# Hand-over from attention to FFN: last router logits, top-k choice and softmax table load moved earlier; one tensor-engine warm-up dropped

A Trainium2 kernel in raw Bass, reviewed for correctness before it was run.

## The reference

~~~python
import numpy as np
import jax
import jax.numpy as jnp
def _softmax(x, axis=-1):
    return jax.nn.softmax(x, axis=axis)
def _gelu(x):
    return jax.nn.gelu(x, approximate=True)
def _silu(x):
    return jax.nn.silu(x)
def _sigmoid(x):
    return jax.nn.sigmoid(x)
def _layernorm(x, axis=-1, eps=1e-05):
    m = jnp.mean(x, axis=axis, keepdims=True)
    v = jnp.var(x, axis=axis, keepdims=True)
    return (x - m) / jnp.sqrt(v + eps)
def _scatter_add(tgt, idx, src, axis=0):
    return tgt.at[idx].add(src)
def _segment_sum(src, seg, n):
    return jax.ops.segment_sum(src, seg, n)
kernel_name = 'mk_xattn_ffn_d1_seqx_r8_3afa29'
def setup_inputs(seed: int=0):
    np.random.seed(seed)
    _w = jnp.asarray
    def _rec_inputs():
        import jax
        import jax.numpy as jnp
        _rk = jax.random.key(seed)
        x = -0.000125 + 0.9999 * jax.random.normal(jax.random.fold_in(_rk, 1), (4, 256, 256), jnp.float32)
        _lenS = 256 - jax.random.randint(jax.random.fold_in(_rk, 7), (4,), 0, max(1, 256 // 4) + 1, jnp.int32)
        _lenS2 = 256 - jax.random.randint(jax.random.fold_in(_rk, 8), (4,), 0, max(1, 256 // 4) + 1, jnp.int32)
        itok_BxS_13_99985 = jax.random.randint(jax.random.fold_in(_rk, 11), (4, 256), 13, 99986, jnp.int32)
        _ctx_2048P = jax.random.normal(jax.random.fold_in(_rk, 12), (4, 16, 256), jnp.float32)
        _ctx_2048c = jax.random.dirichlet(jax.random.fold_in(_rk, 512), 0.3 * jnp.ones((16,), jnp.float32), (4, 256))
        _ctx_2048t = jnp.einsum('bsk,bkd->bsd', _ctx_2048c, _ctx_2048P)
        _ctx_2048t = _ctx_2048t * jax.lax.rsqrt(jnp.mean(jnp.square(_ctx_2048t)) + 1e-12) * 0.953939
        ctx_2048 = 6.82029e-06 + 0.0200006 * (_ctx_2048t + 0.3 * jax.random.normal(jax.random.fold_in(_rk, 612), (4, 256, 256), jnp.float32))
        return (x, itok_BxS_13_99985, ctx_2048)
    x, itok_BxS_13_99985, ctx_2048 = _rec_inputs()
    def _L0_xattn_setup():
        import jax, jax.numpy as jnp
        import numpy as np
        B, S, D = (4, 512, 256)
        E = 4
        F = 1024 // E
        VOCAB = 12500
        key = jax.random.key(seed)
        k1, k2, k3, k4, k5 = jax.random.split(key, 5)
        hidden_states = jax.random.normal(k1, (B, S, D), dtype=jnp.float32)
        token_ids = jax.random.randint(k2, (B, S), 0, VOCAB, dtype=jnp.int64)
        Wg = jax.random.normal(k3, (E, F, D), dtype=jnp.float32) * 0.02
        Wu = jax.random.normal(k4, (E, F, D), dtype=jnp.float32) * 0.02
        Wd = jax.random.normal(k5, (E, D, F), dtype=jnp.float32) * 0.02
        return {'hidden_states': hidden_states, 'token_ids': token_ids, 'Wg': Wg, 'Wu': Wu, 'Wd': Wd}
    _L0_xattn_all = _L0_xattn_setup()
    _L0_xattn_in = {k: v for k, v in _L0_xattn_all.items() if k in ()}
    del _L0_xattn_all
    def _L0_ffn_setup():
        import jax, jax.numpy as jnp
        import numpy as np
        B, S, DIM = (2, 256, 256)
        E, K = (8, 2)
        H = DIM * 4 // 3
        key = jax.random.key(seed)
        ks = jax.random.split(key, 8)
        s = 0.02
        x = jax.random.normal(ks[0], (B, S, DIM), dtype=jnp.float32)
        sw1 = jax.random.normal(ks[1], (H, DIM), dtype=jnp.float32) * s
        sw2 = jax.random.normal(ks[2], (DIM, H), dtype=jnp.float32) * s
        sw3 = jax.random.normal(ks[3], (H, DIM), dtype=jnp.float32) * s
        ew1 = jax.random.normal(ks[4], (E, H, DIM), dtype=jnp.float32) * s
        ew2 = jax.random.normal(ks[5], (E, DIM, H), dtype=jnp.float32) * s
        ew3 = jax.random.normal(ks[6], (E, H, DIM), dtype=jnp.float32) * s
        wr = jax.random.normal(ks[7], (E, DIM), dtype=jnp.float32) * s
        return {'x': x, 'sw1': sw1, 'sw2': sw2, 'sw3': sw3, 'ew1': ew1, 'ew2': ew2, 'ew3': ew3, 'wr': wr}
    _L0_ffn_all = _L0_ffn_setup()
    _L0_ffn_in = {k: v for k, v in _L0_ffn_all.items() if k in ('sw1', 'sw2', 'sw3', 'ew1', 'ew2', 'ew3', 'wr')}
    del _L0_ffn_all
    return {'x': x, 'itok_BxS_13_99985': itok_BxS_13_99985, 'ctx_2048': ctx_2048, 'L0_ffn_sw1': _L0_ffn_in['sw1'], 'L0_ffn_sw2': _L0_ffn_in['sw2'], 'L0_ffn_sw3': _L0_ffn_in['sw3'], 'L0_ffn_ew1': _L0_ffn_in['ew1'], 'L0_ffn_ew2': _L0_ffn_in['ew2'], 'L0_ffn_ew3': _L0_ffn_in['ew3'], 'L0_ffn_wr': _L0_ffn_in['wr']}
def reference(x, itok_BxS_13_99985, ctx_2048, L0_ffn_sw1, L0_ffn_sw2, L0_ffn_sw3, L0_ffn_ew1, L0_ffn_ew2, L0_ffn_ew3, L0_ffn_wr):
    import jax
    import jax.numpy as jnp
    def _L0_xattn_ref(hidden_states, token_ids, Wg, Wu, Wd):
        import jax, jax.numpy as jnp
        import numpy as np
        B, S, D = (4, 512, 256)
        E = 4
        F = 1024 // E
        VOCAB = 12500
        tokens_per_expert = VOCAB // E
        tid = jnp.clip(token_ids, 0, VOCAB - 1)
        expert_ids = jnp.minimum(tid // tokens_per_expert, E - 1)
        out = jnp.zeros_like(hidden_states)
        for e in range(E):
            g = jax.nn.silu(jnp.einsum('bsd,fd->bsf', hidden_states, Wg[e]))
            u = jnp.einsum('bsd,fd->bsf', hidden_states, Wu[e])
            y = jnp.einsum('bsf,df->bsd', g * u, Wd[e])
            out = jnp.where((expert_ids == e)[..., None], y, out)
        return out
    def _L0_ffn_ref(x, sw1, sw2, sw3, ew1, ew2, ew3, wr):
        import jax, jax.numpy as jnp
        import numpy as np
        B, S, DIM = (2, 256, 256)
        E, K = (8, 2)
        H = DIM * 4 // 3
        shared = jax.nn.silu(x @ sw1.T) * (x @ sw3.T) @ sw2.T
        logits = x @ wr.T
        probs = jax.nn.softmax(logits, axis=-1)
        top_p, top_i = jax.lax.top_k(probs, K)
        top_p = top_p / jnp.sum(top_p, axis=-1, keepdims=True)
        gates = jnp.sum(jax.nn.one_hot(top_i, E, dtype=x.dtype) * top_p[..., None], axis=-2)
        u = jnp.einsum('bsd,ehd->bseh', x, ew1)
        v = jnp.einsum('bsd,ehd->bseh', x, ew3)
        h = jax.nn.silu(u) * v
        eo = jnp.einsum('bseh,edh->bsed', h, ew2)
        return shared + jnp.einsum('bsed,bse->bsd', eo, gates)
    x = x + _L0_xattn_ref(_layernorm(x, axis=-1), itok_BxS_13_99985, ctx_2048, ctx_2048, ctx_2048)
    x = x + _L0_ffn_ref(_layernorm(x, axis=-1), L0_ffn_sw1, L0_ffn_sw2, L0_ffn_sw3, L0_ffn_ew1, L0_ffn_ew2, L0_ffn_ew3, L0_ffn_wr)
    return x
_drawn_inputs = setup_inputs
def setup_inputs(seed=0):
    import zlib
    import numpy as np
    out = dict(_drawn_inputs(seed))
    spreads = {}
    factors = {'L0_ffn_ew1': 4.108,
     'L0_ffn_ew2': 4.084,
     'L0_ffn_ew3': 4.066,
     'L0_ffn_wr': 4.71,
     'L0_ffn_sw1': 3.857,
     'L0_ffn_sw2': 3.371,
     'L0_ffn_sw3': 3.369}
    for name, (base, spread) in spreads.items():
        noise = np.random.default_rng([zlib.crc32(name.encode()), seed]).standard_normal(out[name].shape)
        drawn = base * np.exp(spread * noise) if base else spread * noise
        out[name] = jnp.asarray(drawn.astype(out[name].dtype))
    for name, factor in factors.items():
        out[name] = (out[name] * factor).astype(out[name].dtype)
    return out
~~~

## The kernel before

This version passed the check below.

Parts that the change does not touch are left out, as marked.

~~~python
from collections import namedtuple
from contextlib import ExitStack
import concourse.bass as bass
from concourse import mybir
P = 128
T = 1024
D = 256
KD = D // P
TT = T // P
CE = 4
VOCAB = 12500
VSTEP = VOCAB // CE
E = 8
TOPK = 2
H = D * 4 // 3
HP = H + H % 2
NHC = -(-H // P)
HC = [min(c * P, H - P) for c in range(NHC)]
LAST = H - (NHC - 1) * P
RT = (TOPK * T + E * (P - 1)) // P
NT = TT + RT
WARM = {-1: 32, 0: 16, 1: 26, TT + 1: 8}
WARM_FFN = (20, 10)
NX = 3
EPS = 1e-5
U1 = 2 * HP
UNITS = KD + 1
UNIT_AT = [u * U1 for u in range(UNITS)] + [KD * U1 + NHC * D]
BIG = 3.0e38
fp32 = mybir.dt.float32
f32r = mybir.dt.float32r
bf16 = mybir.dt.bfloat16
i32 = mybir.dt.int32
u32 = mybir.dt.uint32
ALU = mybir.AluOpType
ACT = mybir.ActivationFunctionType
AX = mybir.AxisListType.X
Tile = namedtuple("Tile", "n p before")
def tile(g, c):
    return Tile(g * 2 + c, c % 2, g + c // 2)
def build(nc, x_d, ids_d, ctx_d, w13_d, w2_d, wr_d, out_d):
    es = ExitStack()
    with es:
        def sb(name, shape, dt=fp32):
            return es.enter_context(nc.sbuf_tensor(name, shape, dt))
        def sem(name):
            return es.enter_context(nc.semaphore(name))
        x2_dram = nc.dram_tensor("x2_rows", (T, D), fp32).ap()
        h2T_dram = nc.dram_tensor("h2_transposed_rows", (T, D), fp32).ap()
        h2_dram = nc.dram_tensor("h2_rows", (T, D), fp32).ap()
# ... lines 51 to 78 left out
        var = sb("var", [P, 2, 2])
        warm = sb("warm", [P, 1])
        N_CONST = 9
        C = TOPK * TT
        ids = sb("ids", [P, TT], i32)
        idf = sb("idf", [P, TT])
        ge = sb("ge", [P, CE + 1, TT])
        mine = sb("mine", [P, TT, CE])
        iota = sb("iota", [P, P])
        part = sb("part", [P, 1])
        spare = sb("spare", [P, 1])
        nspare = sb("nspare", [P, 1])
# ... lines 91 to 95 left out
        ones8 = sb("ones8", [P, E])
        lg = sb("lg", [P, TT, E])
        top8 = sb("top8", [P, TT, E])
        top8_at = sb("top8_at", [P, TT, E], u32)
        chosen = sb("chosen", [P, TOPK, TT])
        oh = sb("oh", [P, TOPK, TT, E])
# ... lines 102 to 139 left out
        ps = es.enter_context(nc.psum_tensor("ps", [P, 8, 512], fp32))
        ps_in = ps[:, 0, :]
        ps_up = [ps[:, 1:3, :], ps[:, 3:5, :]]
        ps_y4 = ps[:, 3:5, :]
        ps_hid = ps[:, 5, :]
        ps_y = ps[:, 6, :]
        ps_r = ps[:, 7, :]
        inv_tok = ps[:, 7, 128:128 + 2 * RT].rearrange("p (v r) -> p v r", v=2)
        inv_gate = ps[:, 7, 256:256 + 3 * RT].rearrange("p (v r) -> p v r", v=3)
        s_ctx = [sem(f"ctx_loaded{e}") for e in range(CE)]
        s_wr, s_ids = sem("wr_loaded"), sem("ids_loaded")
        s_ctxhi, s_ctxlo = sem("ctx_hi_done"), sem("ctx_lo_done")
        s_ones, s_iota = sem("ones_made"), sem("iota_made")
        s_const, s_eye = sem("constants"), sem("matrices_made")
        s_unit = [sem(f"unit_loaded{u}") for u in range(UNITS)]
        s_uhi, s_ulo = sem("unit_hi_done"), sem("unit_lo_done")
        s_idf, s_ge, s_mine = sem("idf"), sem("ge"), sem("mine")
        s_x = [sem("x_loaded0"), sem("x_loaded1")]
        s_xres = [sem(f"x_residual_loaded{b}") for b in range(NX)]
        s_var1, s_var2 = sem("var1"), sem("var2")
        s_pick0, s_pickp, s_x2p = sem("picked0"), sem("picked_part"), sem("x2_part")
        s_st1, s_mv1, s_rs, s_n1 = sem("stats1"), sem("mv1"), sem("rstd"), sem("normed1")
        s_A1, s_hi1, s_lo1 = sem("in_transposed1"), sem("inT_hi1"), sem("inT_lo1")
        s_B1, s_pick, s_silu1, s_hid1 = sem("up1"), sem("picked"), sem("silu1"), sem("hid1")
        s_C1, s_hhi1, s_hlo1 = sem("hid_transposed1"), sem("hidT_hi1"), sem("hidT_lo1")
        s_D1, s_acc1, s_x2 = sem("down1"), sem("x2_partial"), sem("x2_ready")
        s_st2, s_mv2, s_h2 = sem("stats2"), sem("mv2"), sem("h2_ready")
        s_E1, s_h2T, s_F1, s_lg = sem("h2_transposed"), sem("h2T_copied"), sem("logits"), sem("logits_copied")
        s_x2st = [sem(f"x2_stored{b}") for b in range(NX)]
        s_h2st = [sem("h2_stored0"), sem("h2_stored1")]
        s_h2Tst = sem("h2T_stored")
        s_rows = [sem("h2T_loaded0"), sem("h2T_loaded1")]
        s_res = [sem("residual_loaded0"), sem("residual_loaded1")]
        s_gath = [sem("rows_gathered0"), sem("rows_gathered1")]
        s_A, s_hi, s_lo = sem("routed_in_transposed"), sem("inT_hi_done"), sem("inT_lo_done")
        s_B, s_silu, s_hid = sem("up_done"), sem("silu_done"), sem("hid_done")
        s_C, s_hhi, s_hlo = sem("hid_transposed"), sem("hidT_hi_done"), sem("hidT_lo_done")
        s_D, s_y = sem("down_done"), sem("y_ready")
        s_init = [sem("sums_started0"), sem("sums_started1")]
        s_spare = sem("spare_rows_written")
        s_added = sem("sum_added")
        s_dv = sem("vector_routing_step")
        s_pl = sem("gpsimd_routing_step")
        s_taken, s_rank, s_te = sem("taken"), sem("ranked"), sem("tile_experts")
        s_max8, s_at8 = sem("top8"), sem("top8_at")
        s_sm, s_exp = sem("softmax_shifted"), sem("softmax_exp")
        s_lof, s_place1h_first = sem("places_known"), sem("place_onehots_first")
# ... lines 187 to 190 left out
        def unit(u, part_, e):
            return part_[0][:, e, u * U1:(u + 1) * U1] if u < KD else part_[1][:, e, :]
        def peeled(i):
            def at(k):
                n = i + k
                return Tile(n, n % 2, n // 2) if 0 <= n < NT else None
            return at
        def shared(j):
            return isinstance(j.n, int) and j.n < TT
        def in_T(j):
            return rows[:, j.p, :] if shared(j) else ps_in[:, 0:D]
        def inputs_next(at):
            j = at(1)
            return j if j is not None and not (shared(j) and j.n > 2) else None
        def inputs_ahead(at):
            j = at(2)
            return j if j is not None and shared(j) and j.n > 2 else None
        def h2T_of(t):
            return h2T[:, :] if t < TT - 1 else picked[:, :]
        def store_results(eng, t):
            eng.wait_ge(s_h2, t + 1)
            eng.dma_start(h2_dram[bass.ts(t, P), :], h2[:, t % 2, :]).then_inc(s_h2st[t % 2], 16)
            eng.dma_start(x2_dram[bass.ts(t, P), :], x2[:, t % NX, :]).then_inc(s_x2st[t % NX], 16)
        def pipeline(eng, first, lo, hi, end, count, step):
            def alone(i):
                step(lambda k: Tile(i + k, (i + k) % 2, (i + k) // 2) if 0 <= i + k < count else None)
            for i in range(first, lo):
                alone(i)
            if hi > lo:
                with eng.Fori(lo // 2, hi // 2) as g:
                    for c in (0, 1):
                        step(lambda k: tile(g, c + k))
            for i in range(hi, end):
                alone(i)
        HI, LO = (w13_hi, w2_hi), (w13_lo, w2_lo)
# ... lines 226 to 293 left out
        def _(pool):
            pool.memset(ones[:, :], 1.0).then_inc(s_ones, 1)
            one = dict(allow_small_or_imprecise_dtypes=True)
            pool.iota(iota[:, :], [[1, P]], base=0, channel_multiplier=0, **one).then_inc(s_iota, 1)
            pool.iota(part[:, :], [[1, 1]], base=0, channel_multiplier=1, **one).then_inc(s_iota, 1)
            pool.memset(minus_half[:, :], -0.5).then_inc(s_const, 1)
            pool.memset(ones8[:, :], 1.0).then_inc(s_const, 1)
# ... lines 301 to 363 left out
            def gate_lists():
                pool.wait_ge(s_tokens, 1)
                for v, of in enumerate((gpart[:, 0, :], gpart[:, 1, :], grest[:, 1, :])):
                    pool.tensor_tensor(gates3[:, :, v, :], tile1h, of.unsqueeze(2).to_broadcast([P, C, RT]),
                                       ALU.mult).then_inc(s_gates3, 1)
            pool.wait_ge(s_slots, 2)
            for r in range(-2, RT + 3):
                if r == 0:
                    gate_lists()
                if r + 2 < RT:
                    n = r + 2
                    if n < 2:
                        pool.wait_ge(s_lo, n + TT - 1)
                    else:
                        pool.wait_ge(s_A, n - 1)
                    pool.indirect_dma_start(out=rows[:, n % 2, :], out_offset=None, in_=h2_dram,
                                            in_offset=bass.IndirectOffsetOnAxis(ap=src[:, n:n + 1], axis=0),
                                            ).then_inc(s_gath[n % 2], 16)
                if r - 3 >= 0:
                    n = r - 3
                    pool.wait_ge(s_y, n + TT + 1)
                    if n == 0:
                        pool.wait_ge(s_spare, 16)
                        for p in (0, 1):
                            pool.wait_ge(s_init[p], 16 * (TT // 2))
                    else:
                        pool.wait_ge(s_added, n * 16)
                    pool.indirect_dma_start(out=out_d, in_=y_sb[:, n % 2, :], in_offset=None,
# ... lines 392 to 394 left out
        def _(act):
# ... lines 396 to 402 left out
            act.wait_ge(s_iota, 2)
            act.activation(warm[:, :], part[:, :], ACT.Silu)
            raw = stage[:, 0:KD * CE * D].rearrange("p (k n) -> p k n", k=KD)
            def ctx_high(e):
# ... lines 407 to 411 left out
            def silu_of(j):
                act.wait_ge(s_B, j.n + 1)
                if not (isinstance(j.n, int) and j.n == 0):
                    act.wait_ge(s_hid, j.n)
                act.activation(silu[:, :], ps_up[j.p][:, 0, 0:HP], ACT.Silu).then_inc(s_silu, 1)
            def input_high(j):
                if j is not None:
                    if shared(j):
                        act.wait_ge(s_rows[j.p], 16 * (j.before + 1))
                    else:
                        act.wait_ge(s_A, j.n - TT + 1)
                    act.activation(inT_hi[:, j.p, :], in_T(j), ACT.Copy).then_inc(s_hi, 1)
            def hidden_high(at):
                if j := at(-1):
                    act.wait_ge(s_C, j.n + 1)
                    act.activation(hidT_hi[:, j.p, :], ps_hid[:, 0:NHC * P], ACT.Copy).then_inc(s_hhi, 1)
            def ffn(at, input_first=False):
                if input_first:
                    input_high(inputs_next(at))
                if j := at(0):
                    silu_of(j)
                if not input_first:
                    input_high(inputs_next(at))
                hidden_high(at)
                input_high(inputs_ahead(at))
            def silu_last(at):
                hidden_high(at)
                silu_of(at(0))
                input_high(inputs_ahead(at))
            for i in range(-1, TT + 3):
                a, b, c, e = i + 1, i, i - 1, i - 3
                if 0 <= c < TT:
                    act.wait_ge(s_C1, c + 1)
                    act.activation(hidT_hi[:, c % 2, 0:D], ps_hid[:, 0:D], ACT.Copy).then_inc(s_hhi1, 1)
                if i == TT + 1:
                    ffn(peeled(0))
                if 0 <= e < TT - 1:
                    store_results(act, e)
                if 0 <= i - 1 <= E:
                    high(i * UNITS - 1)
                if 0 <= b < TT:
                    act.wait_ge(s_B1, b + 1)
                    if b:
                        act.wait_ge(s_hid1, b)
                    act.activation(picked[:, :], ps_up[0][:, 0, 0:D], ACT.Copy,
                                   scale=mine[:, b, 0:1]).then_inc(s_pick0, 1)
                if 0 <= a < TT:
                    act.wait_ge(s_A1, a + 1)
# ... lines 460 to 465 left out
                if a == TT:
                    ffn(peeled(-1))
                if 0 <= e < TT:
                    act.wait_ge(s_E1, e + 1)
                    if 0 < e < TT - 1:
                        act.wait_ge(s_F1, e)
                        act.wait_ge(s_h2Tst, 16 * e)
                    act.activation(h2T_of(e), ps_y[:, 0:D], ACT.Copy).then_inc(s_h2T, 1)
                if 0 <= i <= E:
                    high(i * UNITS)
                if 0 <= b < TT:
                    act.wait_ge(s_pick, b + 1)
                    act.activation(silu[:, 0:D], picked[:, :], ACT.Silu).then_inc(s_silu1, 1)
                if 0 <= i <= E:
                    for u in range(1, UNITS - 1):
                        high(i * UNITS + u)
                if NX <= i < TT:
                    act.wait_ge(s_x2st[i % NX], 16 * (i // NX))
                    act.dma_start(x2[:, i % NX, :], x_d[bass.ts(i, P), :]).then_inc(s_xres[i % NX], 16)
            ffn(peeled(1), input_first=True)
            act.wait_ge(s_sm, 1)
            act.activation(sm[:, :, :], sm[:, :, :], ACT.Exp).then_inc(s_exp, 1)
            silu_last(peeled(2))
            pipeline(act, 3, TT, NT - 1, NT + 1, NT, ffn)
        @block.vector
        def _(dve):
            steps = [0]
            def link(ins):
                steps[0] += 1
                ins.then_inc(s_dv, 1)
                dve.wait_ge(s_dv, steps[0])
            def stats1(n):
                p = n % 2
                dve.wait_ge(s_x[p], 16 * (n // 2 + 1))
                dve.bn_stats(stats[:, p, :], rows[:, p, :]).then_inc(s_st1, 1)
# ... lines 501 to 507 left out
            def stats_h2(n):
                p = n % 2
                dve.wait_ge(s_x2, n + 1)
                dve.bn_stats(stats2[:, p, :], x2[:, n % NX, :]).then_inc(s_st2, 1)
                yield
# ... lines 513 to 538 left out
            dve.wait_ge(s_iota, 2)
            link(dve.tensor_scalar(ident[:, :], iota[:, :], part[:, 0:1], None, ALU.is_equal))
            dve.tensor_scalar(below[:, :], iota[:, :], part[:, 0:1], None, ALU.is_gt).then_inc(s_eye, 1)
            in_turn(stats1(0))
            dve.wait_ge(s_ids, 16)
            link(dve.tensor_copy(idf[:, :], ids[:, :]))
            for e in range(1, CE):
                last = dve.tensor_scalar(ge[:, e, :], idf[:, :], float(e * VSTEP), None, ALU.is_ge)
            link(last)
            mt = mine[:, :, :].rearrange("p t e -> p e t")
            dve.tensor_scalar(mt[:, 0, :], ge[:, 1, :], -1.0, 1.0, ALU.mult, ALU.add)
            dve.tensor_tensor(mt[:, 1:CE - 1, :], ge[:, 1:CE - 1, :], ge[:, 2:CE, :], ALU.subtract)
            dve.tensor_copy(mt[:, CE - 1, :], ge[:, CE - 1, :]).then_inc(s_mine, 1)
            norm1(0)
            def ctx_low(e):
# ... lines 554 to 558 left out
            for e in range(CE // 2):
                ctx_low(e)
            dve.wait_ge(s_mine, 1)
            def pick(out, src4, n, start, done_part, done):
                for e in range(start, CE):
                    at_ = src4[:, e // 2, (e % 2) * D:(e % 2 + 1) * D]
                    dve.scalar_tensor_tensor(out, at_, mine[:, n, e:e + 1], out, ALU.mult, ALU.add)\
                       .then_inc(done if e == CE - 1 else done_part, 1)
                    yield
                    if e < CE - 1:
                        dve.wait_ge(done_part, n * (CE - 1 - start) + e - start + 1)
            def down(n):
                dve.wait_ge(s_D1, n + 1)
                dve.wait_ge(s_xres[n % NX], 16 * (n // NX + 1))
                return pick(x2[:, n % NX, :], ps_y4, n, 0, s_x2p, s_x2)
            def input_low(j):
                if j is not None:
                    dve.wait_ge(s_hi, j.n + 1)
                    dve.tensor_tensor(inT_lo[:, j.p, :], in_T(j), inT_hi[:, j.p, :].bitcast(fp32),
                                      ALU.subtract).then_inc(s_lo, 1)
            def ffn(at, before_hid=None, after_hid=None):
                input_low(inputs_next(at))
                if j := at(-1):
                    dve.wait_ge(s_hhi, j.n + 1)
                    dve.tensor_tensor(hidT_lo[:, j.p, :], ps_hid[:, 0:NHC * P], hidT_hi[:, j.p, :].bitcast(fp32),
                                      ALU.subtract).then_inc(s_hlo, 1)
                if before_hid is not None:
                    before_hid()
                if j := at(0):
                    dve.wait_ge(s_silu, j.n + 1)
                    dve.tensor_tensor(hid[:, j.p, 0:HP], silu[:, :], ps_up[j.p][:, 1, 0:HP], ALU.mult).then_inc(s_hid, 1)
                if after_hid is not None:
                    after_hid()
                input_low(inputs_ahead(at))
                if j := at(-2):
                    dve.wait_ge(s_D, j.n + 1)
                    if shared(j):
                        dve.wait_ge(s_res[j.p], 16 * (j.before + 1))
                        if j.n >= 2:
                            dve.wait_ge(s_init[j.p], 16 * j.before)
                        dve.tensor_tensor(y_sb[:, j.p, :], ps_y[:, 0:D], x2[:, j.p, :], ALU.add).then_inc(s_y, 1)
                    else:
                        r = j.n - TT
                        if isinstance(r, int) and r < 2:
                            dve.wait_ge(s_init[j.p], 16 * (TT // 2))
                        else:
                            dve.wait_ge(s_added, 16 * (r - 1))
                        dve.tensor_scalar(y_sb[:, j.p, :], ps_y[:, 0:D], sgate[:, bass.ds(r, 1)], None,
                                          ALU.mult).then_inc(s_y, 1)
            for i in range(-1, TT + 6):
                a, b, c, d, n = i + 1, i, i - 1, i - 2, i + 2
                if 0 <= i - 6 < TT:
                    dve.wait_ge(s_max8, i - 5)
                    dve.max_index(top8_at[:, i - 6, :], top8[:, i - 6, :], lg[:, i - 6, :]).then_inc(s_at8, 1)
                if 0 <= i - 5 < TT:
                    dve.wait_ge(s_lg, i - 4)
                    dve.max(top8[:, i - 5, :], lg[:, i - 5, :]).then_inc(s_max8, 1)
                def hidden_low():
                    dve.wait_ge(s_hhi1, c + 1)
                    dve.tensor_tensor(hidT_lo[:, c % 2, 0:D], ps_hid[:, 0:D], hidT_hi[:, c % 2, 0:D].bitcast(fp32),
                                      ALU.subtract).then_inc(s_hlo1, 1)
                if 0 <= c < TT - 1:
                    hidden_low()
                in_turn(down(d) if 0 <= d < TT else (), stats1(n) if 2 <= n < TT and i >= 0 else ())
                if c == TT - 1:
                    hidden_low()
                if i == TT + 1:
                    ffn(peeled(0))
                if 0 <= b < TT:
                    dve.wait_ge(s_pick0, b + 1)
                in_turn(pick(picked[:, :], ps_up[0], b, 1, s_pickp, s_pick) if 0 <= b < TT else (),
                        stats_h2(d) if 0 <= d < TT else ())
                if 0 <= a < TT:
                    dve.wait_ge(s_hi1, a + 1)
                    dve.tensor_tensor(inT_lo[:, a % 2, :], ps_in[:, 0:D], inT_hi[:, a % 2, :].bitcast(fp32),
                                      ALU.subtract).then_inc(s_lo1, 1)
                if a == TT:
                    ffn(peeled(-1))
                if i == -1:
                    for e in range(CE // 2, CE):
                        ctx_low(e)
                    in_turn(stats1(1))
                if 0 <= b < TT:
                    dve.wait_ge(s_silu1, b + 1)
                    dve.tensor_tensor(hid[:, b % 2, 0:D], silu[:, 0:D], picked[:, :], ALU.mult).then_inc(s_hid1, 1)
                if 0 <= d < TT:
                    norm_h2(d)
                if 0 <= n < TT:
                    norm1(n)
                if 0 <= i - 4 < TT:
                    def logits():
                        dve.wait_ge(s_F1, i - 3)
                        dve.tensor_copy(lg[:, i - 4, :], ps_r[:, 0:E]).then_inc(s_lg, 1)
                    if i == TT + 3:
                        ffn(peeled(1), after_hid=logits)
                    else:
                        logits()
            def wide(x, shape):
                return x.to_broadcast(shape)
            def all_e(x):
                return x.unsqueeze(2).to_broadcast([P, TT, E])
            def over_t(x):
                return x.unsqueeze(1).to_broadcast([P, TT, E])
            def choose():
                dve.wait_ge(s_const, N_CONST)
                dve.wait_ge(s_at8, TT)
                link(dve.tensor_copy(chosen[:, :, :], top8_at[:, :, 0:TOPK].rearrange("p t k -> p k t")))
                link(dve.tensor_tensor(oh[:, :, :, :].rearrange("p k t e -> p (k t) e"),
                                       chosen[:, :, :].rearrange("p k t -> p (k t)").unsqueeze(2).to_broadcast([P, C, E]),
                                       iota[:, 0:E].unsqueeze(1).to_broadcast([P, C, E]), ALU.is_equal))
                dve.tensor_tensor(taken[:, 0:TT, :], oh[:, 0, :, :], oh[:, 1, :, :], ALU.add).then_inc(s_taken, 1)
                dve.tensor_tensor(sm[:, :, :], lg[:, :, :], top8[:, :, 0:1].to_broadcast([P, TT, E]),
                                  ALU.subtract).then_inc(s_sm, 1)
            def bases():
                dve.wait_ge(s_rank, 1)
                count = ps_r[:, TT * E:(TT + 1) * E]
                link(dve.tensor_tensor(cmpk[:, :, :], count.unsqueeze(2).to_broadcast([P, E, TT]), k128[:, :, :],
                                       ALU.is_gt))
                link(dve.tensor_reduce(ntl[:, :], cmpk[:, :, :], AX, ALU.add))
                link(dve.tensor_tensor_scan(base[:, 1:E], ones8[:, 1:E], ntl[:, 0:E - 1], 0.0, ALU.mult, ALU.add))
            def places():
                rank = ps_r[:, 0:TT * E].rearrange("p (t e) -> p t e", t=TT)
                link(dve.scalar_tensor_tensor(slot_e[:, :, :], over_t(base[:, :]), float(P), rank, ALU.mult, ALU.add))
                link(dve.tensor_tensor(tpx[:, :, :, :], oh[:, :, :, :],
                                       slot_e[:, :, :].unsqueeze(1).to_broadcast([P, TOPK, TT, E]), ALU.mult))
                link(dve.tensor_reduce(pos[:, :, :], tpx[:, :, :, :], AX, ALU.add))
                link(dve.tensor_copy(posi[:, :], pos[:, :, :].rearrange("p k t -> p (k t)")))
# ... lines 686 to 690 left out
            def place_onehots():
                dve.wait_ge(s_ulo, (E + 1) * UNITS)
                dve.tensor_tensor(place1h[:, TT:, :], lof[:, TT:].unsqueeze(2).to_broadcast([P, TT, P]),
                                  iota[:, :].unsqueeze(1).to_broadcast([P, TT, P]), ALU.is_equal).then_inc(s_place1h, 1)
            def token_lists():
                link(dve.tensor_tensor(tile1h, hif[:, :].unsqueeze(2).to_broadcast([P, C, RT]),
                                       iota[:, 0:RT].unsqueeze(1).to_broadcast([P, C, RT]), ALU.is_equal))
                for k in range(TOPK):
                    dve.tensor_tensor(tokens[:, k * TT:(k + 1) * TT, 0, :], tile1h[:, k * TT:(k + 1) * TT, :],
                                      tile1[:, :].unsqueeze(2).to_broadcast([P, TT, RT]), ALU.mult)
                dve.tensor_scalar(tokens[:, :, 1, :], tile1h, part[:, 0:1], None, ALU.mult).then_inc(s_tokens, 1)
            def slots():
                dve.wait_ge(s_inv, 1)
# ... lines 704 to 706 left out
                yield dve.scalar_tensor_tensor(tok[:, :], tile_of, float(P), tok[:, :], ALU.mult, ALU.add)
                dve.tensor_scalar(src[:, :], tok[:, :], 0.0, None, ALU.max).then_inc(s_slots, 1)
                yield dve.tensor_scalar(off[:, :], used[:, :], nspare[:, 0:1], spare[:, 0:1], ALU.mult, ALU.add)
                dve.tensor_tensor(dst[:, :], tok[:, :], off[:, :], ALU.add).then_inc(s_slots, 1)
            def tile_experts():
                yield dve.tensor_tensor(fend[:, :], base[:, :], ntl[:, :], ALU.add)
                yield dve.tensor_tensor(cmpj[:, :, :], fend[:, :].unsqueeze(1).to_broadcast([P, RT, E]),
                                        iota[:, 0:RT].unsqueeze(2).to_broadcast([P, RT, E]), ALU.is_le)
                yield dve.tensor_reduce(tef[:, :], cmpj[:, :, :], AX, ALU.add)
                dve.tensor_scalar(te[:, :], tef[:, :], float(E - 1), 1.0, ALU.min, ALU.add).then_inc(s_te, 1)
            def slots_and_experts():
                for chain in (slots(), tile_experts()):
                    for ins in chain:
                        link(ins)
            def slot_gates():
                dve.wait_ge(s_invg, 1)
                link(dve.tensor_copy(sgate[:, :], inv_gate[:, 2, :]))
                link(dve.tensor_tensor(sgate[:, :], sgate[:, :], inv_gate[:, 1, :], ALU.add))
                link(dve.tensor_tensor(sgate[:, :], sgate[:, :], inv_gate[:, 0, :], ALU.add))
            choose()
            turns = {2: [places], 3: [place_onehots], 4: [token_lists], 5: [slots_and_experts], 9: [slot_gates]}
            for i in range(2, TT + 2):
                ffn(peeled(i), before_hid=bases if i == 2 else None)
                for turn in turns.get(i, []):
                    turn()
            pipeline(dve, TT + 2, TT + 4, NT - 1, NT + 2, NT, ffn)
        @block.tensor
        def _(pe):
            def products(out, terms, done):
                n = len(terms) * 3
                q = 0
                for (ah, al), (bh, bl) in terms:
                    for a, b in ((ah, bh), (ah, bl), (al, bh)):
                        last = pe.matmul(out, a, b, start=q == 0, stop=q == n - 1)
                        q += 1
                if done is not None:
                    last.then_inc(done, 1)
            def transposes(out, of, starts, done):
# ... lines 745 to 747 left out
            def both(hi, lo, p, k):
                return hi[:, p, k * P:(k + 1) * P], lo[:, p, k * P:(k + 1) * P]
            def four(out, hi, lo, p, done, first=False):
                for b in range(2):
                    if first:
                        pe.wait_ge(s_ctxlo, (b + 1) * CE // 2)
                    cols = slice(b * 2 * D, (b + 1) * 2 * D)
                    terms = [(both(hi, lo, p, k), (ctx_hi[:, k, cols], ctx_lo[:, k, cols])) for k in range(KD)]
                    products(out[:, b, :], terms, done if b else None)
            def layer1(i):
                a, b, c, d, e, f = i + 1, i, i - 1, i - 1, i - 3, i - 4
# ... lines 759 to 763 left out
                if 0 <= c < TT:
                    pe.wait_ge(s_hid1, c + 1)
                    if c:
                        pe.wait_ge(s_hlo1, c)
                    transposes(ps_hid, hid[:, c % 2, :], range(0, D, P), s_C1)
                if 0 <= b < TT:
                    pe.wait_ge(s_lo1, b + 1)
                    if b:
                        pe.wait_ge(s_pick, b)
                    four(ps_up[0], inT_hi, inT_lo, b % 2, s_B1, first=b == 0)
                if 0 <= a < TT:
                    pe.wait_ge(s_n1, a + 1)
# ... lines 776 to 783 left out
                if 0 <= f < TT:
                    if f == 0:
                        pe.wait_ge(s_wr, 16)
                    else:
                        pe.wait_ge(s_lg, f)
                    pe.wait_ge(s_h2T, f + 1)
                    for k in range(KD):
                        last = pe.matmul(ps_r[:, 0:E], h2T_of(f)[:, k * P:(k + 1) * P], wr_sb[:, k, :], start=k == 0,
                                         stop=k == KD - 1)
                    last.then_inc(s_F1, 1)
                if 0 <= d < TT:
                    pe.wait_ge(s_hlo1, d + 1)
                    if d:
                        pe.wait_ge(s_x2, d)
                    four(ps_y4, hidT_hi, hidT_lo, d % 2, s_D1)
            def rank():
                pe.wait_ge(s_taken, 1)
                pe.wait_ge(s_lg, TT)
                out = ps_r[:, 0:(TT + 1) * E].rearrange("p (t e) -> p t e", e=E)
                pe.matmul(out, below[:, :], taken[:, :, :], start=True, stop=False)
                for t in range(TT):
                    n = TT - t
                    last = pe.matmul(out[:, t + 1:, :], ones[:, :],
                                     taken[:, t, :].unsqueeze(1).to_broadcast([P, n, E]),
                                     start=False, stop=t == TT - 1)
                last.then_inc(s_rank, 1)
            def invert(out, lists):
                for c in range(C):
                    last = pe.matmul(out, place1h[:, c, :], lists[:, c, :, :], start=c == 0, stop=c == C - 1)
                return last
            def invert_tokens():
                pe.wait_ge(s_place1h_first, TT)
# ... lines 816 to 821 left out
            def expert(j):
                if shared(j):
                    return 0
                return pe.value_load(te[0:1, bass.ds(j.n - TT, 1)], min_val=1, max_val=E)
            experts = {}
            def rows_in(j):
                experts[j.n] = expert(j)
                if shared(j):
                    return
                pe.wait_ge(s_gath[j.p], 16 * (j.before - TT // 2 + 1))
                if j.n > TT:
                    pe.wait_ge(s_lo, j.n)
                transposes(ps_in, rows[:, j.p, :], range(0, D, P), s_A)
            def up(j):
# ... lines 836 to 839 left out
                for half in range(2):
                    terms = [(both(inT_hi, inT_lo, j.p, k),
                              tuple(w[:, e, k * U1 + half * HP:k * U1 + (half + 1) * HP] for w in (w13_hi, w13_lo)))
                             for k in range(KD)]
                    products(ps_up[j.p][:, half, 0:HP], terms, s_B if half else None)
            def ffn(at, before_up=None):
                if j := at(1):
                    rows_in(j)
                if j := at(-1):
                    pe.wait_ge(s_hid, j.n + 1)
                    if not (isinstance(j.n, int) and j.n == 0):
                        pe.wait_ge(s_hlo, j.n)
                    transposes(ps_hid, hid[:, j.p, :], HC, s_C)
                if j := at(-2):
                    pe.wait_ge(s_hlo, j.n + 1)
                    if not (isinstance(j.n, int) and j.n == 0):
                        pe.wait_ge(s_y, j.n)
                    terms = [(both(hidT_hi, hidT_lo, j.p, c),
                              tuple(w[:, experts[j.n], c * D:(c + 1) * D] for w in (w2_hi, w2_lo))) for c in range(NHC)]
                    products(ps_y[:, 0:D], terms, s_D)
                if before_up is not None:
                    before_up()
                if j := at(1):
                    up(j)
            def warm_up(n, bank):
                for _ in range(n):
                    pe.matmul(bank[:, 0:P], ones[:, :], ones[:, :], start=True, stop=True)
            def before_up0():
                warm_up(WARM_FFN[0], ps_hid)
                pe.wait_ge(s_x2, TT)
            def before_up1():
                layer1(TT + 3)
                pe.wait_ge(s_hid, 1)
                warm_up(WARM_FFN[1], ps_up[0][:, 0, :])
            pe.wait_ge(s_ones, 1)
            warm_up(WARM[-1], ps_hid)
            pe.wait_ge(s_eye, 1)
            for i in range(-1, TT + 2):
                if i >= 0 and i in WARM:
                    if i >= 2:
                        pe.wait_ge(s_hlo1, min(i - 1, TT))
                    warm_up(WARM[i], ps_hid)
                layer1(i)
            ffn(peeled(0), before_up=before_up0)
            layer1(TT + 2)
            ffn(peeled(1), before_up=before_up1)
            turns = {2: rank, 5: invert_tokens, 8: invert_gates}
            for i in range(2, TT + 2):
                if i == TT - 1:
                    pe.wait_ge(s_te, 1)
                    pe.wait_ge(s_ulo, (E + 1) * UNITS)
                ffn(peeled(i), before_up=turns.get(i))
            pipeline(pe, TT + 2, TT + 2, TT + 2, NT + 2, NT, ffn)
def kernel(x, itok_BxS_13_99985, ctx_2048, L0_ffn_sw1, L0_ffn_sw2, L0_ffn_sw3, L0_ffn_ew1, L0_ffn_ew2, L0_ffn_ew3,
           L0_ffn_wr):
# ... lines 895 to 897 left out
    def arr(a):
        return np.ascontiguousarray(np.asarray(a))
    x, ctx = arr(x), arr(ctx_2048)
    ids = arr(itok_BxS_13_99985)
# ... lines 902 to 916 left out
    }
    nc = bacc.Bacc("TRN2", target_bir_lowering=False, num_devices=1)
    aps = [nc.dram_tensor("in_" + n, a.shape, mybir.dt.from_np(a.dtype), kind="ExternalInput").ap() for n, a in arrays.items()]
    out = nc.dram_tensor("out", (T + P, D), fp32, kind="ExternalOutput").ap()
    build(nc, *aps, out)
    r = run_bass_kernel_spmd(nc, [{"in_" + n: a for n, a in arrays.items()}], core_ids=[0])
    return r.results[0]["out"][:T].reshape(x.shape)
~~~

## The change

The change shortens the path from the last token tile's logits to routing. The vector engine copies the final logits before the low half of the hidden transpose, then finishes the top-8 search and `choose()` inside `ffn(peeled(1))` instead of after two extra loop trips. The scalar engine issues a small `Exp` on a scratch column ahead of the real softmax exponential, so its table load overlaps the wait for `s_sm`. The second FFN warm-up and several unused names and semaphores are removed.

~~~diff
--- before.py
+++ after.py
@@ -19,15 +19,14 @@
 LAST = H - (NHC - 1) * P
 RT = (TOPK * T + E * (P - 1)) // P
 NT = TT + RT
 WARM = {-1: 32, 0: 16, 1: 26, TT + 1: 8}
-WARM_FFN = (20, 10)
+WARM_FFN = 20
 NX = 3
 EPS = 1e-5
 U1 = 2 * HP
 UNITS = KD + 1
 UNIT_AT = [u * U1 for u in range(UNITS)] + [KD * U1 + NHC * D]
-BIG = 3.0e38
 fp32 = mybir.dt.float32
 f32r = mybir.dt.float32r
 bf16 = mybir.dt.bfloat16
 i32 = mybir.dt.int32
@@ -152,18 +151,18 @@
         s_ones, s_iota = sem("ones_made"), sem("iota_made")
         s_const, s_eye = sem("constants"), sem("matrices_made")
         s_unit = [sem(f"unit_loaded{u}") for u in range(UNITS)]
         s_uhi, s_ulo = sem("unit_hi_done"), sem("unit_lo_done")
-        s_idf, s_ge, s_mine = sem("idf"), sem("ge"), sem("mine")
+        s_mine = sem("mine")
         s_x = [sem("x_loaded0"), sem("x_loaded1")]
         s_xres = [sem(f"x_residual_loaded{b}") for b in range(NX)]
         s_var1, s_var2 = sem("var1"), sem("var2")
         s_pick0, s_pickp, s_x2p = sem("picked0"), sem("picked_part"), sem("x2_part")
         s_st1, s_mv1, s_rs, s_n1 = sem("stats1"), sem("mv1"), sem("rstd"), sem("normed1")
         s_A1, s_hi1, s_lo1 = sem("in_transposed1"), sem("inT_hi1"), sem("inT_lo1")
         s_B1, s_pick, s_silu1, s_hid1 = sem("up1"), sem("picked"), sem("silu1"), sem("hid1")
         s_C1, s_hhi1, s_hlo1 = sem("hid_transposed1"), sem("hidT_hi1"), sem("hidT_lo1")
-        s_D1, s_acc1, s_x2 = sem("down1"), sem("x2_partial"), sem("x2_ready")
+        s_D1, s_x2 = sem("down1"), sem("x2_ready")
         s_st2, s_mv2, s_h2 = sem("stats2"), sem("mv2"), sem("h2_ready")
         s_E1, s_h2T, s_F1, s_lg = sem("h2_transposed"), sem("h2T_copied"), sem("logits"), sem("logits_copied")
         s_x2st = [sem(f"x2_stored{b}") for b in range(NX)]
         s_h2st = [sem("h2_stored0"), sem("h2_stored1")]
@@ -424,16 +423,18 @@
             def hidden_high(at):
                 if j := at(-1):
                     act.wait_ge(s_C, j.n + 1)
                     act.activation(hidT_hi[:, j.p, :], ps_hid[:, 0:NHC * P], ACT.Copy).then_inc(s_hhi, 1)
-            def ffn(at, input_first=False):
+            def ffn(at, input_first=False, before_ahead=None):
                 if input_first:
                     input_high(inputs_next(at))
                 if j := at(0):
                     silu_of(j)
                 if not input_first:
                     input_high(inputs_next(at))
                 hidden_high(at)
+                if before_ahead is not None:
+                    before_ahead()
                 input_high(inputs_ahead(at))
             def silu_last(at):
                 hidden_high(at)
                 silu_of(at(0))
@@ -481,9 +482,9 @@
                         high(i * UNITS + u)
                 if NX <= i < TT:
                     act.wait_ge(s_x2st[i % NX], 16 * (i // NX))
                     act.dma_start(x2[:, i % NX, :], x_d[bass.ts(i, P), :]).then_inc(s_xres[i % NX], 16)
-            ffn(peeled(1), input_first=True)
+            ffn(peeled(1), input_first=True, before_ahead=lambda: act.activation(warm[:, :], part[:, :], ACT.Exp))
             act.wait_ge(s_sm, 1)
             act.activation(sm[:, :, :], sm[:, :, :], ACT.Exp).then_inc(s_exp, 1)
             silu_last(peeled(2))
             pipeline(act, 3, TT, NT - 1, NT + 1, NT, ffn)
@@ -575,10 +576,12 @@
                 if j is not None:
                     dve.wait_ge(s_hi, j.n + 1)
                     dve.tensor_tensor(inT_lo[:, j.p, :], in_T(j), inT_hi[:, j.p, :].bitcast(fp32),
                                       ALU.subtract).then_inc(s_lo, 1)
-            def ffn(at, before_hid=None, after_hid=None):
+            def ffn(at, before_hidT=None, before_hid=None, after_hid=None):
                 input_low(inputs_next(at))
+                if before_hidT is not None:
+                    before_hidT()
                 if j := at(-1):
                     dve.wait_ge(s_hhi, j.n + 1)
                     dve.tensor_tensor(hidT_lo[:, j.p, :], ps_hid[:, 0:NHC * P], hidT_hi[:, j.p, :].bitcast(fp32),
                                       ALU.subtract).then_inc(s_hlo, 1)
@@ -604,16 +607,28 @@
                         else:
                             dve.wait_ge(s_added, 16 * (r - 1))
                         dve.tensor_scalar(y_sb[:, j.p, :], ps_y[:, 0:D], sgate[:, bass.ds(r, 1)], None,
                                           ALU.mult).then_inc(s_y, 1)
-            for i in range(-1, TT + 6):
+            def copy_logits(n):
+                dve.wait_ge(s_F1, n + 1)
+                dve.tensor_copy(lg[:, n, :], ps_r[:, 0:E]).then_inc(s_lg, 1)
+            def order_logits(n):
+                dve.wait_ge(s_lg, n + 1)
+                dve.max(top8[:, n, :], lg[:, n, :]).then_inc(s_max8, 1)
+            def find_logits(n):
+                dve.wait_ge(s_max8, n + 1)
+                dve.max_index(top8_at[:, n, :], top8[:, n, :], lg[:, n, :]).then_inc(s_at8, 1)
+            def last_logits():
+                find_logits(TT - 2)
+                order_logits(TT - 1)
+                find_logits(TT - 1)
+                choose()
+            for i in range(-1, TT + 4):
                 a, b, c, d, n = i + 1, i, i - 1, i - 2, i + 2
-                if 0 <= i - 6 < TT:
-                    dve.wait_ge(s_max8, i - 5)
-                    dve.max_index(top8_at[:, i - 6, :], top8[:, i - 6, :], lg[:, i - 6, :]).then_inc(s_at8, 1)
-                if 0 <= i - 5 < TT:
-                    dve.wait_ge(s_lg, i - 4)
-                    dve.max(top8[:, i - 5, :], lg[:, i - 5, :]).then_inc(s_max8, 1)
+                if i - 6 >= 0:
+                    find_logits(i - 6)
+                if i - 5 >= 0:
+                    order_logits(i - 5)
                 def hidden_low():
                     dve.wait_ge(s_hhi1, c + 1)
                     dve.tensor_tensor(hidT_lo[:, c % 2, 0:D], ps_hid[:, 0:D], hidT_hi[:, c % 2, 0:D].bitcast(fp32),
                                       ALU.subtract).then_inc(s_hlo1, 1)
@@ -644,20 +659,10 @@
                 if 0 <= d < TT:
                     norm_h2(d)
                 if 0 <= n < TT:
                     norm1(n)
-                if 0 <= i - 4 < TT:
-                    def logits():
-                        dve.wait_ge(s_F1, i - 3)
-                        dve.tensor_copy(lg[:, i - 4, :], ps_r[:, 0:E]).then_inc(s_lg, 1)
-                    if i == TT + 3:
-                        ffn(peeled(1), after_hid=logits)
-                    else:
-                        logits()
-            def wide(x, shape):
-                return x.to_broadcast(shape)
-            def all_e(x):
-                return x.unsqueeze(2).to_broadcast([P, TT, E])
+                if 0 <= i - 4 < TT - 1:
+                    copy_logits(i - 4)
             def over_t(x):
                 return x.unsqueeze(1).to_broadcast([P, TT, E])
             def choose():
                 dve.wait_ge(s_const, N_CONST)
@@ -722,9 +727,9 @@
                 dve.wait_ge(s_invg, 1)
                 link(dve.tensor_copy(sgate[:, :], inv_gate[:, 2, :]))
                 link(dve.tensor_tensor(sgate[:, :], sgate[:, :], inv_gate[:, 1, :], ALU.add))
                 link(dve.tensor_tensor(sgate[:, :], sgate[:, :], inv_gate[:, 0, :], ALU.add))
-            choose()
+            ffn(peeled(1), before_hidT=lambda: copy_logits(TT - 1), after_hid=last_logits)
             turns = {2: [places], 3: [place_onehots], 4: [token_lists], 5: [slots_and_experts], 9: [slot_gates]}
             for i in range(2, TT + 2):
                 ffn(peeled(i), before_hid=bases if i == 2 else None)
                 for turn in turns.get(i, []):
@@ -864,14 +869,13 @@
             def warm_up(n, bank):
                 for _ in range(n):
                     pe.matmul(bank[:, 0:P], ones[:, :], ones[:, :], start=True, stop=True)
             def before_up0():
-                warm_up(WARM_FFN[0], ps_hid)
+                warm_up(WARM_FFN, ps_hid)
                 pe.wait_ge(s_x2, TT)
             def before_up1():
                 layer1(TT + 3)
                 pe.wait_ge(s_hid, 1)
-                warm_up(WARM_FFN[1], ps_up[0][:, 0, :])
             pe.wait_ge(s_ones, 1)
             warm_up(WARM[-1], ps_hid)
             pe.wait_ge(s_eye, 1)
             for i in range(-1, TT + 2):
~~~

## The check

The check is the build for the chip, then a run in the instruction-level simulator with its race detector on. The run must end, and the outputs must be finite and agree with the reference within bounds. The ways it can end:

A. it passes
B. a data race: two accesses to the same memory (SBUF, PSUM or DRAM) that nothing orders, a PSUM bank conflict among them
C. a semaphore race: a wait that different increments can meet, or an increment or clear that is not ordered with a wait and can change what the wait sees
D. deadlock or hang: instructions wait on each other for ever, whether the build finds the cycle, the simulator stops, or the run times out
E. NaN or inf turns up in an output or on the way
F. wrong values: finite, but they differ from the reference by more than the check allows
G. a read of memory that was never written or still holds another tile's data, or an access out of bounds
H. the build refuses the kernel: no space, an operand or instruction that the hardware rules do not allow, or a check of the builder such as low-precision accumulation
I. the chip stops the program with an error

## The review, before the run

Numbers used: `TT` = 8, `RT` = 23, `NT` = 31.

**Logit steps on the vector engine.** The loop now ends at i = 11.
- `copy_logits(i - 4)` runs for tiles 0 to 6, `order_logits` for 0 to 6, and `find_logits` for 0 to 5.
- The new `ffn(peeled(1), ...)` adds copy 7, find 6, order 7, find 7.
- `s_lg`, `s_max8` and `s_at8` therefore each reach 8. Find 6 needs `s_max8` ≥ 7, which order 6 supplied at i = 11.
- `choose` is defined before `last_logits` is called, so the closure resolves.

**Deadlock.** `copy_logits(7)` now waits for `s_F1` ≥ 8 before `hidT_lo` of tile 0.
- On the tensor engine that product is in `layer1(TT + 3)`, called from `before_up1`. It follows only the tile 0 hidden transposes, which need `s_hid` ≥ 1.
- It needs `s_lg` ≥ 7 (copy 6, vector i = 10) and `s_h2T` ≥ 8 (scalar i = 10).
- In that call `at(-2)` is None, so the tensor engine does not wait for `s_hlo` first.
- `choose()` now precedes `input_low` of tile 3, which needs `s_hi` ≥ 4. The scalar engine does that `input_high` before `act.wait_ge(s_sm, 1)`. No cycle is visible.

**PSUM.**
- `ps_r`: the tile 7 product waits for copy 6, and `rank()` still waits for `s_lg` ≥ `TT`.
- `ps_hid`: `hidT_lo` still follows `s_hhi`.
- `ps_up[0]`: only a warm-up write is removed, and `pe.wait_ge(s_hid, 1)` stays, so tile 0's readers are finished before `up(2)`.

**Choice data.** `sm`, `taken`, `oh` and `chosen` have the same producers and waits as before, and `choose` still waits for `s_at8` = `TT`. The deleted `s_idf`, `s_ge`, `s_acc1`, `wide`, `all_e` and `BIG` have no use in the code shown.

**The new scalar instruction.** `act.activation(warm[:, :], part[:, :], ACT.Exp)` deserves the least trust.
- Ordering is fine. `part` was awaited with `act.wait_ge(s_iota, 2)` and stays constant.
- The earlier `Silu` write to `warm` is ordered through many later scalar-to-vector-to-scalar waits such as `s_hid1`. Nothing reads `warm`.
- The value is the problem. `pool.iota(part[:, :], [[1, 1]], base=0, channel_multiplier=1, **one)` makes `part[p] = p`, from 0 to 127, and `part` is fp32 by the default of `sb`.
- The call passes no scale and no bias. exp(88) is about 1.7e38 and fits; exp(89) is about 4.5e38, above the fp32 maximum of 3.4e38.
- Partitions 89 to 127, 39 of them, therefore produce +inf in `warm`.
- The existing `Silu` warm-up on the same column is harmless because silu(127) is about 127. Swapping only the function makes the borrowed input unsafe.
- The inf is dead data and cannot reach `out`, so values would still agree. A simulator that requires finite instruction results stops here, before routing begins.
- A bounded input such as `ones[:, 0:1]`, or `scale=0.0`, would load the same table safely.

The real softmax `Exp` is safe, since `sm` is `lg` minus the row maximum and so at most zero. The table motive is sound: the Trainium skill's page "ScalarE: Activation LUTs" puts a switch to another table set at about 2.7 µs.

**Numerics elsewhere.** No arithmetic on the result path changes; only order and overlap do.

The remaining doubt is whether non-finite values are checked in a scratch tile or only in outputs. The left-out lines (`up`, the constants) are unchanged and passed before.

A 0.18, B 0.03, C 0.01, D 0.02, E 0.73, F 0.01, G 0.01, H 0.01, I 0.00

Forecast: E

## The result

The version produced NaN or inf.

~~~text
NonfiniteError: dt.float32@part_set:[[1, 128], [1, 1]]_acted has 39 nonfinite elements, 30.46875%
~~~

## The repair

A later version passed the same check. Against the failing version:

~~~diff
--- before.py
+++ after.py
@@ -477,19 +477,20 @@
                 if 0 <= b < TT:
                     act.wait_ge(s_pick, b + 1)
                     act.activation(silu[:, 0:D], picked[:, :], ACT.Silu).then_inc(s_silu1, 1)
                 if 0 <= i <= E:
                     for u in range(1, UNITS - 1):
                         high(i * UNITS + u)
                 if NX <= i < TT:
                     act.wait_ge(s_x2st[i % NX], 16 * (i // NX))
                     act.dma_start(x2[:, i % NX, :], x_d[bass.ts(i, P), :]).then_inc(s_xres[i % NX], 16)
-            ffn(peeled(1), input_first=True, before_ahead=lambda: act.activation(warm[:, :], part[:, :], ACT.Exp))
+            ffn(peeled(1), input_first=True, before_ahead=lambda: act.activation(
+                warm[:, :], minus_one[:, :], ACT.Exp))
             act.wait_ge(s_sm, 1)
             act.activation(sm[:, :, :], sm[:, :, :], ACT.Exp).then_inc(s_exp, 1)
             silu_last(peeled(2))
             pipeline(act, 3, TT, NT - 1, NT + 1, NT, ffn)
         @block.vector
         def _(dve):
             steps = [0]
             def link(ins):
                 steps[0] += 1
~~~

## Why

**The fault.** The scalar engine's call after the layer-1 loop gained a hook: `before_ahead=lambda: act.activation(warm[:, :], part[:, :], ACT.Exp)`. It runs an `Exp` early, so that the table load is done before the softmax `Exp` behind `act.wait_ge(s_sm, 1)`. Only the side effect is wanted, but the instruction still computes a value on every partition.

**What the operand holds.** `part` is filled by `pool.iota(part[:, :], [[1, 1]], base=0, channel_multiplier=1, **one)`. With base 0 and multiplier 1, partition p holds p, so the column runs from 0 to 127. `part = sb("part", [P, 1])` takes the default `fp32`. The activation passes no scale and no bias, so partition p gets exp(p).

**The arithmetic.** The largest finite fp32 number is about 3.40e38. exp(88) is about 1.65e38 and fits; exp(89) is about 4.49e38 and does not. The overflow therefore covers partitions 89 to 127, which is 127 − 89 + 1 = 39 values. The tool reports "39 nonfinite elements, 30.46875%", and 39/128 is exactly 0.3046875. Its label carries `dt.float32`, a pattern of 128 by 1, and the words `part_set` and `acted`. That fits the result of an activation on `part`, although nothing shown defines the label format.

The earlier warm-up, `act.activation(warm[:, :], part[:, :], ACT.Silu)`, reads the same column safely. silu(x) stays near x for large x, so its largest result is about 127. That line was in the version that passed.

**Why the softmax is not the source.** `sm` is `lg` minus `top8[:, :, 0:1]`, the row maximum, so the arguments of that `Exp` are at most zero. `sm` is also `[P, TT, E]`-shaped work, not a 128-by-1 column.

**The repair.** One operand changes: `part[:, :]` becomes `minus_one[:, :]`. The function, the destination `warm` and the place in the program stay the same. The lines that fill `minus_one` are left out; if it holds what its name says, each result is exp(−1), about 0.37. This removes the overflow itself, since the same instruction now produces finite numbers. It does not hide a bad result from the check. The rest of the repair is a line break inside the call.

**What has nothing to do with it.** These parts are the same in the repaired version, which passed:
- the moved logit steps `copy_logits`, `order_logits`, `find_logits` and `last_logits`;
- `choose()` moved inside `ffn(peeled(1), ...)`;
- the dropped second warm-up on `ps_up[0]`;
- the removed semaphores and helpers.

**What is not settled.** The failing run ended at the non-finite result, so it says nothing about later steps; the passing run covers those. Nothing shown says whether the check inspects every instruction's result or only some kinds. Other bounded operands, such as `ones[:, 0:1]`, would by the same arithmetic give finite results (not run).

## On a chip

By the code shown, any infinities in `warm` would do no harm on a chip: `warm` is written only by the two warm-up activations and nothing printed reads it, so they cannot reach `out`. The table load would still be done, so here only the checker objects. This rests on the code alone; no chip run is shown, and some lines are left out.

## The review in hindsight

The forecast was right and named the instruction. The deciding step was to evaluate the borrowed operand instead of stopping at its ordering: `part` is 0 to 127, exp(89) exceeds the fp32 maximum, and "Partitions 89 to 127, 39 of them, therefore produce +inf in `warm`". The tool's count is the same 39.

The review also kept two questions apart: whether the value is finite, and whether it matters to the result. It called the infinities dead data and gave most of its remaining chance, 0.18 of 0.27, to a pass, which is the case where only outputs are examined. The run settled that doubt: a scratch result was enough to stop it.

Its clearance of the rescheduled logit steps, semaphore counts and `ps_r` ordering also held, because the repaired version kept all of them and passed.

## What to carry to other kernels

When an instruction is issued only for its side effect, such as loading an activation table, work out its result over the whole operand as for live data: the simulator here stopped on infinities in a scratch column. An operand that is safe under one function may overflow under another; in fp32, `Exp` with no scale or bias overflows from an argument of 89 on the integers. Give a warm-up a constant on which its function is finite, not an index column that happens to be at hand.
